# A change to a kernel

A Trainium2 kernel in raw Bass. Each change is traced through the code before it is run; then its result is given, and at the end why.

## The inputs

From the reference program:

~~~python
kernel_name = 'mk_decoder_preln_d1_seqx_r8_14d6cb'
~~~

The reference program's inputs, by name, type and shape:

~~~text
x: float32 [8, 128, 256]
ctx_2048: float32 [8, 128, 256]
L0_attn_W_dq: float32 [256, 128]
L0_attn_W_uq: float32 [128, 224]
L0_attn_W_qr: float32 [128, 32]
L0_attn_W_dkv: float32 [256, 170]
L0_attn_W_ukv: float32 [170, 480]
L0_attn_W_kr: float32 [256, 32]
L0_attn_W_o: float32 [256, 256]
L0_attn_q_ln_w: float32 [128]
L0_attn_q_ln_b: float32 [128]
L0_attn_kv_ln_w: float32 [170]
L0_attn_kv_ln_b: float32 [170]
L0_xattn_Wh: float32 [2, 128, 128]
L0_xattn_wg_w: float32 [256, 256]
L0_xattn_wo_w: float32 [256, 256]
L0_xattn_gn_gamma: float32 [256]
L0_xattn_gn_beta: float32 [256]
L0_ffn_gate_w: float32 [16, 256]
L0_ffn_w_gate_up: float32 [16, 256, 352]
L0_ffn_w_down: float32 [16, 176, 256]
L0_ffn_shared_gate_up: float32 [256, 704]
L0_ffn_shared_down: float32 [352, 256]
~~~

## The kernel

This version passes the check below. Parts that the changes do not touch are left out, as marked.

~~~python
import numpy as np
import concourse.bass as bass
from concourse import mybir
from contextlib import ExitStack
T = 128
B = 8
D = 256
KD = D // 128
H, DH = 16, 16
HN = 14
NOPE = HN * DH
ROPE = (H - HN) * DH
QP = D // 2
KP = 2 * D // 3
KPH = KP // 2
MW = QP + KP + 2 * ROPE
QW = D + ROPE
CH = 4
NC = H // CH
HD = 128
XH = D // HD
E = 16
# ... lines 23 to 28 stand in the diff
MASKED = -1e30
VB = 8 * 2 * DH + DH
DUMMY = SLOTS
RB = 4
PAIRS = B // 2
C_ID, C_ROPE, C_HEAD, C_DECAY = 0, 128, 128 + 4 * DH, 128 + 4 * DH + 8
C_IOTA = C_DECAY + XH * T
C_N = C_IOTA + E
R_THR, R_LOW, R_BLK, R_SLOT, R_TOK, R_DUMMY = (int(v) for v in np.cumsum([0, B, E * E, BLOCKS, T, 2 * B]))
R_RING = R_DUMMY + BLOCKS
R_N = R_RING + RB
def constants():
    c = np.zeros((128, C_N), np.float32)
# ... lines 42 to 71 left out
def decoder_layer(nc, x, x_t, ctx_in, table, table_b, table_r, w_m, w_q, w_kv, w_out, ln_q, ln_kv, wh, wh_t, wg, wo, gn,
# ... lines 73 to 76 left out
    with ctx:
        def sb(name, shape, dt=f32):
            return ctx.enter_context(nc.sbuf_tensor(name, shape, dt))
        def sem(name):
            return ctx.enter_context(nc.semaphore(name))
# ... lines 82 to 85 left out
        idf = tab[:, C_ID:C_ID + 128]
# ... lines 87 to 103 left out
        sgu_s = sb("sgu_s", [128, KD, 2 * SI])
        x_s = sb("x_s", [128, B, D])
# ... lines 106 to 118 left out
        v_s = sb("v_s", [128, 3, 2, VB])
# ... lines 120 to 146 left out
        bank = [ctx.enter_context(nc.psum_tensor(f"bank{i}", [128, 512], f32)) for i in range(8)]
        NX = 3
        XPARTS = [(0, 1), (1, 3), (3, 8)]
        ld_x = [sem(f"ld_x{i}") for i in range(NX)]
        (ld_table, ld_table_b, ld_w_m, ld_w_q, ld_w_kv, ld_ln, ld_w_out, ld_ctx0, ld_ctx1, ld_wh, ld_wh_t,
         ld_wg_wo, ld_gate, ld_shared, ld_gate_up, ld_down) = [sem(n) for n in (
            "ld_table ld_table_b ld_w_m ld_w_q ld_w_kv ld_ln ld_w_out ld_ctx0 ld_ctx1 ld_wh ld_wh_t ld_wg_wo ld_gate "
            "ld_shared ld_gate_up ld_down").split()]
        ld_table_r, ld_identity, ld_x_t = sem("ld_table_r"), sem("ld_identity"), sem("ld_x_t")
        pe_w_mean, dve_centred, dve_latents = sem("pe_w_mean"), sem("dve_centred"), sem("dve_latents")
        dve_block_hot, act_block_numbers, dve_block_numbers = sem("dve_block_hot"), sem("act_block_numbers"), sem("dve_block_numbers")
        set_ones, set_pool, set_mean = sem("set_ones"), sem("set_pool"), sem("set_mean")
        (pe_x_T, pe_latents, pe_latents_T, pe_keys_values, pe_queries, pe_qk_T, pe_scores, pe_probs_T,
         pe_weighed, pe_rden_T, pe_attn_out, pe_x1_T, pe_cross_scores) = [sem(n) for n in (
            "pe_x_T pe_latents pe_latents_T pe_keys_values pe_queries pe_qk_T pe_scores pe_probs_T pe_weighed "
            "pe_rden_T pe_attn_out pe_x1_T pe_cross_scores").split()]
        pe_gates, act_gates = sem("pe_gates"), sem("act_gates")
        pe_wh_square, pe_ctx_keys, pe_ctx_values = sem("pe_wh_square"), sem("pe_ctx_keys"), sem("pe_ctx_values")
        chain = sem("chain")
        (dve_x_var, dve_x_normed, dve_queries, dve_qk_T, dve_row_max, dve_x1, dve_x1_var,
         dve_x1_normed, dve_latents_var, dve_latents_normed, dve_attn_normed, dve_rden) = [sem(n) for n in (
            "dve_x_var dve_x_normed dve_queries dve_qk_T dve_row_max dve_x1 dve_x1_var dve_x1_normed "
            "dve_latents_var dve_latents_normed dve_attn_normed dve_rden").split()]
        (act_exp, act_keys_values, act_rden_T, act_x_T, act_probs_T, act_x1_T,
         act_latents, act_wh_square, act_ctx_keys, act_ctx_values) = [sem(n) for n in (
            "act_exp act_keys_values act_rden_T act_x_T act_probs_T act_x1_T "
            "act_latents act_wh_square act_ctx_keys act_ctx_values").split()]
        (pool_x_rstd, pool_latents_rstd, pool_x1_rstd, pool_rden_spread) = [sem(n) for n in (
            "pool_x_rstd pool_latents_rstd pool_x1_rstd pool_rden_spread").split()]
        (dve_decayed, pe_mix, dve_mix_var, pool_mix_rstd, dve_mix_normed, pe_mix_T, act_mix_T,
         pool_gated, pe_cross_out, dve_x2_var, pool_x2_rstd, dve_ffn_in, pe_ffn_in_T, act_ffn_in_T,
         pe_logits) = [sem(n) for n in (
            "dve_decayed pe_mix dve_mix_var pool_mix_rstd dve_mix_normed pe_mix_T act_mix_T pool_gated "
            "pe_cross_out dve_x2_var pool_x2_rstd dve_ffn_in pe_ffn_in_T act_ffn_in_T pe_logits").split()]
        dve_x2, pe_shared_up = sem("dve_x2"), sem("pe_shared_up")
# ... lines 182 to 191 stand in the diff
         pe_expert_down, dve_expert_out) = [sem(n) for n in (
            "pe_block_T dve_block_T pe_expert_up act_expert_silu dve_hidden pe_hidden_T act_hidden_T "
            "pe_expert_down dve_expert_out").split()]
        dma_token_outputs = [sem(f"dma_token_outputs{i}") for i in range(B)]
        dve_ring = sem("dve_ring")
        dve_first_sum, dve_second_sum, dma_out = sem("dve_first_sum"), sem("dve_second_sum"), sem("dma_out")
        def carve(t, cols):
            flat, at = t
            t[1] = at + cols
            return flat[:, at:at + cols]
        prr = [pr_s[:].rearrange("p r h t -> p (r h t)"), 0]
        ptr = [prT[:].rearrange("p r h t -> p (r h t)"), 0]
        qtr = [qkT[:].rearrange("p r h t -> p (r h t)"), 0]
# ... lines 205 to 216 left out
        xfT = ck_s
        lg = carve(qtr, B * E).rearrange("p (t e) -> p t e", t=B)
        ex = carve(qtr, B * E).rearrange("p (t e) -> p t e", t=B)
        prob = carve(qtr, B * E).rearrange("p (t e) -> p t e", t=B)
        s8 = sb("s8", [128, 8, B])
        oh = carve(qtr, 2 * B * E).rearrange("p (k t e) -> p k t e", k=2, t=B)
        t128 = carve(qtr, 2 * B * E).rearrange("p (k t e) -> p k t e", k=2, t=B)
        ohp = carve(qkr, 2 * B * E).rearrange("p (k t e) -> p k t e", k=2, t=B)
        mb = sb("mb", [128, B, E], bf16)
        cmp = carve(qkr, E * E).rearrange("p (a b) -> p a b", a=E)
        nb = sb("nb", [128, 3, E])
        posi = sb("posi", [128, 3, 2 * B], i32)
        posf = sb("posf", [128, 3, 2 * B])
        bcmp = carve(qkr, BLOCKS * E)[0:1, :].rearrange("p (a b) -> p a b", a=BLOCKS)
# ... lines 231 to 241 stand in the diff
        hot = carve(qxr, B * T).bitcast(bf16).rearrange("p (n t) -> p n t", n=2 * B)
        num = carve(qxr, 2 * B * BLOCKS).rearrange("p (n b) -> p n b", n=2 * B)
        num_b = carve(qxr, 2 * B * BLOCKS).bitcast(bf16).rearrange("p (f n b) -> p f n b", f=2, n=2 * B)
        bx = carve(qxr, RB * D).rearrange("p (r n) -> p r n", r=RB)
        yg = [half.rearrange("p (r k d) -> p r k d", r=B // 2, k=2) for half in
              (cv_s[:].rearrange("p b h e -> p (b h e)"), x1_s[:].rearrange("p b d -> p (b d)"))]
        yg = [yg[t // (B // 2)][:, t % (B // 2)] for t in range(B)]
        bs = carve(prr, 2 * I).rearrange("p (r n) -> p r n", r=2)
        bh = carve(prr, 2 * I).rearrange("p (r n) -> p r n", r=2)
        bhT = carve(ptr, 4 * T)[0:IH, :].rearrange("p (r k t) -> p r k t", r=2, k=2)
        idx = ptr[0][:, ptr[1]:].bitcast(i32)[:, 0:2 * BLOCKS].rearrange("p (k b) -> p k b", k=2)
        ids = ptr[0][:, ptr[1] + 64:ptr[1] + 64 + 4 * BLOCKS].rearrange("p (k b) -> p k b", k=4)
        def xpart(b):
# ... lines 255 to 257 left out
        def _(sp):
            xv = x.rearrange("b p d -> p b d")
            sp.dma_start(x_s[:, 0:1, :], xv[:, 0:1, :]).then_inc(ld_x[0], 16)
            sp.dma_start(wm_s[:], w_m.rearrange("(k p) n -> p k n", p=128)).then_inc(ld_w_m, 16)
            sp.dma_start(x_s[:, 1:3, :], xv[:, 1:3, :]).then_inc(ld_x[1], 16)
# ... lines 263 to 268 left out
            sp.dma_start(x_s[:, 3:8, :], xv[:, 3:8, :]).then_inc(ld_x[2], 16)
# ... lines 270 to 274 left out
            sp.dma_start(sgu_s[:], s_gu_d.rearrange("(k p) n -> p k n", p=128)).then_inc(ld_shared, 16)
# ... lines 276 to 288 left out
            sp.dma_start(sdn_s[:, 0:2, :], s_dn_d[0:256, :].rearrange("(k p) n -> p k n", p=128)).then_inc(ld_shared, 16)
            sp.dma_start(sdn_s[0:SI - 256, 2, :], s_dn_d[256:SI, :]).then_inc(ld_shared, 16)
            for q in range(PAIRS):
# ... lines 292 to 305 left out
        def _(pool):
            nc.gpsimd.memset(halfpow[:], -0.5).then_inc(set_pool, 1)
            nc.gpsimd.memset(v_s[:], 0.0).then_inc(set_pool, 1)
# ... lines 309 to 360 left out
            pool.wait_ge(dma_ffn_in, 16 * PAIRS)
# ... lines 362 to 374 left out
        def _(pe):
            mm, tr = nc.tensor.matmul, nc.tensor.transpose
            def front_transpose(b):
# ... lines 378 to 380 left out
                for k in range(KD):
                    last = tr(bank[5][:, k * T:(k + 1) * T], xh[:, b % 2, k * 128:(k + 1) * 128], idf)
                last.then_inc(pe_x_T, 1)
            def front_project(b):
# ... lines 385 to 391 left out
                for k in range(KD):
                    last = mm(latent_bank(b)[:, 0:MW], xT[:, b, k, :] if b < 2 else xTr[:, k, b - 2, :], wm_s[:, k, :],
                              start=k == 0, stop=k == KD - 1)
                last.then_inc(pe_latents, 1)
            def weight_mean():
                pe.wait_ge(set_mean, 1)
                for k in range(KD):
                    last = mm(bank[2][:, 0:MW], mean_w[:], wm_s[:, k, :], start=k == 0, stop=k == KD - 1)
                last.then_inc(pe_w_mean, 1)
            def latent_transpose(b):
                pe.wait_ge(dve_latents_normed, b + 1)
                tr(latent_bank(b)[:, 0:T], lat[:, b % 2, 0:QP], idf)
                for k in range(2):
                    last = tr(latent_bank(b)[0:KPH, (k + 1) * T:(k + 2) * T],
                              lat[:, b % 2, QP + k * KPH:QP + (k + 1) * KPH], idf)
                last.then_inc(pe_latents_T, 1)
            def keys_values(b):
# ... lines 409 to 415 left out
                for k in range(2):
                    last = mm(bank[3][:, 0:NOPE + D], ckvT[:, b % 2, k, :], wkv_s[:, k, :], start=k == 0, stop=k == 1)
                last.then_inc(pe_keys_values, 1)
                mm(latent_bank(b)[:, 0:QW], cqT[:, b % 2, :], wq_s[:], start=True, stop=True).then_inc(pe_queries, 1)
            def qk_transpose(b):
# ... lines 421 to 428 left out
                for k in range(4):
                    last = tr(qk_bank(b)[:, k * T:(k + 1) * T], qk[:, b % 2, k * 128:(k + 1) * 128], idf)
                last.then_inc(pe_qk_T, 1)
            def mask(b, r):
                if b:
                    pe.wait_ge(act_exp, NC * (b - 1) + r + 1)
                mm(score_bank(r)[:].rearrange("p (h k) -> p h k", h=CH), idb, maskb.unsqueeze(1).to_broadcast([128, CH, T]),
                   start=True, stop=False, skip_group_check=True)
            def scores(b):
                pe.wait_ge(dve_qk_T, b + 1)
                for g in range(2):
                    for r in range(NC):
                        rows = slice(32 * r, 32 * r + 32)
                        last = mm(score_bank(r)[:, g * 2 * T:(g + 1) * 2 * T].rearrange("p (h k) -> p h k", h=2),
# ... lines 443 to 445 left out
            def prob_transpose(n):
# ... lines 447 to 449 left out
                for h in range(CH):
                    last = tr(bank[2][:, h * T:(h + 1) * T], pr_s[:, n % 2, h, :], idf)
                last.then_inc(pe_probs_T, 1)
            def weigh_values(n):
# ... lines 454 to 458 left out
                for h in range(CH):
                    v0 = (4 * half + h) * 2 * DH
                    v0 = VB - DH + v0 if par else v0
                    last = mm(bank[6][2 * DH * h:2 * DH * (h + 1), half * T:(half + 1) * T],
                              v_s[:, b % 3].rearrange("p a n -> p (a n)")[:, v0:v0 + 2 * DH], prT[:, n % 2, h, :],
# ... lines 464 to 467 left out
            def rden_transpose(b):
                pe.wait_ge(pool_rden_spread, b + 1)
                for k in range(KD):
                    last = tr(bank[6][:, (KD + k) * T:(KD + k + 1) * T],
                              rdx[:, k * T:(k + 1) * T], idf)
                last.then_inc(pe_rden_T, 1)
            def out_project(b):
# ... lines 475 to 480 left out
                for k in range(KD):
                    last = mm(out_bank(b)[:, 0:D], oT[:, b % 2, k, :], wout_s[:, k, :], start=k == 0, stop=k == KD - 1)
                last.then_inc(pe_attn_out, 1)
            def cross_transpose(b):
                pe.wait_ge(dve_x1_normed, b + 1)
                pe.wait_ge(act_keys_values, min(b + 4, B))
                for k in range(KD):
                    last = tr(out_bank(b)[:, k * T:(k + 1) * T], xb[:, b % 2, k * 128:(k + 1) * 128], idf)
                last.then_inc(pe_x1_T, 1)
            def cross_scores(b):
# ... lines 491 to 493 left out
                for h in range(XH):
                    last = mm(bank[7][:, h * T:(h + 1) * T], ck_s[:, h, b, :], qx_s[:, b, XH + h, :],
                              start=b == 0 and h == 0, stop=b == B - 1, skip_group_check=True)
                last.then_inc(pe_cross_scores, 1)
            def wh_square():
                pe.wait_ge(ld_wh_t, 16)
                for h in range(XH):
                    last = mm(bank[7][:, h * HD:(h + 1) * HD], wht_s[:, h, :], wht_s[:, h, :], start=True, stop=True)
                last.then_inc(pe_wh_square, 1)
            def ctx_keys(g, h):
# ... lines 504 to 507 left out
                mm(ctx_key_bank(g, h)[:].rearrange("p (j t) -> p j t", j=4), whm_s[:, h, :], cT[:, h, 4 * g:4 * g + 4, :],
                   start=True, stop=True).then_inc(pe_ctx_keys, 1)
            def ctx_values(g, j):
# ... lines 511 to 515 left out
                for u in range(2):
                    for h in range(XH):
                        last = mm(ctx_value_bank(g, j)[:, u * D + h * HD:u * D + (h + 1) * HD],
                                  cT[:, h, 4 * g + 2 * j + u, :], wh_s[:, h, :], start=True, stop=True)
                last.then_inc(pe_ctx_values, 1)
            def gates(q, m):
# ... lines 522 to 524 left out
                for k in range(KD):
                    last = mm(bank[4][:, 2 * m * T:2 * (m + 1) * T], wg_s[:, k, m * 128:(m + 1) * 128],
# ... lines 527 to 621 left out
            def cross_mix(q):
                pe.wait_ge(dve_decayed, 1)
                o = bank[mix_bank[q]][:].rearrange("p (b h e) -> p b h e", b=2, h=XH)
                for h in range(XH):
                    last = mm(o[:, :, h, :], aT[:, h, :], cv_s[:, 2 * q:2 * q + 2, h, :],
                              start=h == 0, stop=h == XH - 1, skip_group_check=True)
                last.then_inc(pe_mix, 1)
            def mix_transpose(q):
# ... lines 630 to 632 left out
                for b in range(2):
                    for k in range(KD):
                        last = tr(bank[2][:, (2 * k + b) * T:(2 * k + b + 1) * T],
                                  yh[q % 2][:, b, k * 128:(k + 1) * 128], idf)
                last.then_inc(pe_mix_T, 1)
            def cross_out(q):
                pe.wait_ge(pool_gated, q + 1)
                if q >= 2:
                    pe.wait_ge(dve_x2, q - 1)
                for b in range(2):
                    for k in range(KD):
                        last = mm(bank[cross_bank[q % 2]][:, b * D:(b + 1) * D], zT[q % 2][:, k, b, :], wo_s[:, k, :],
                                  start=b == 0 and k == 0, stop=b == 1 and k == KD - 1, skip_group_check=True)
                last.then_inc(pe_cross_out, 1)
            def ffn_transpose(q):
                pe.wait_ge(dve_ffn_in, q + 1)
                if q >= 1:
                    pe.wait_ge(act_ffn_in_T, q)
                for b in range(2):
                    for k in range(KD):
                        last = tr(bank[4][:, (2 * k + b) * T:(2 * k + b + 1) * T],
                                  x1_s[:, 2 * q + b, k * 128:(k + 1) * 128], idf)
                last.then_inc(pe_ffn_in_T, 1)
            def router(q):
                pe.wait_ge(act_ffn_in_T, q + 1)
                for b in (2 * q, 2 * q + 1):
                    for k in range(KD):
# ... lines 660 to 691 stand in the diff
                pe.wait_ge(set_ones, 1)
                rank = bank[2][:, 0:B * E]
                for t in range(B - 1):
                    mm(rank[:, (t + 1) * E:].rearrange("p (t e) -> p t e", e=E), onesb[:],
                       mb[:, t:t + 1, :].to_broadcast([128, B - 1 - t, E]), start=t == 0, stop=False,
                       skip_group_check=True)
                mm(rank, trib, mb[:].rearrange("p t e -> p (t e)"), start=False, stop=True, skip_group_check=True)
                for t in range(B):
                    last = mm(bank[2][:, B * E:(B + 1) * E], onesb[:], mb[:, t, :], start=t == 0, stop=t == B - 1)
                last.then_inc(pe_counts, 1)
            def slot_table():
                pe.wait_ge(dve_slot_hot, 1)
                pe.wait_ge(dve_block_numbers, 1)
                pe.wait_ge(act_block_numbers, 1)
                for k in range(2):
                    for t in range(B):
                        for f in range(2):
                            last = mm(bank[5][:, k * BLOCKS:(k + 1) * BLOCKS], hot[:, k * B + t, :],
                                      num_b[:, f, k * B + t, :], start=t == 0 and f == 0, stop=t == B - 1 and f == 1)
                last.then_inc(pe_slot_table, 1)
            def block_transpose(slot, nth, i):
# ... lines 713 to 715 left out
                for k in range(KD):
                    last = tr(bank[6 + slot % 2][:, k * T:(k + 1) * T], bx[:, slot, k * 128:(k + 1) * 128], idf)
                last.then_inc(pe_block_T, 1)
            def hidden_transpose(i, par):
# ... lines 720 to 722 left out
                for k in range(2):
                    last = tr(bank[1][0:IH, k * T:(k + 1) * T], bh[:, par, k * IH:(k + 1) * IH], idf)
                last.then_inc(pe_hidden_T, 1)
            def expert_up(i, par, e):
# ... lines 727 to 729 left out
                for k in range(KD):
                    last = mm(bank[2 + par][:, 0:2 * I], bxT[:, par, k, :], gu_s[:, k, bass.ds(e, 1), :],
                              start=k == 0, stop=k == KD - 1)
                last.then_inc(pe_expert_up, 1)
            def expert_down(i, par, e):
                pe.wait_ge(act_hidden_T, i + 1)
                for k in range(2):
                    last = mm(bank[4 + par][:, 0:D], bhT[:, par, k, :], dn_s[:, k, bass.ds(e, 1), :],
# ... lines 738 to 740 left out
            def read_expert(i, slot):
                pe.reg_load(expert_reg[slot], bei[0:1, bass.ds(i, 1)])
            def expert(slot):
                return pe.snap(expert_reg[slot], min_val=0, max_val=E - 1)
            def step(i, j, nth):
# ... lines 746 to 748 left out
                read_expert(i + 1, (j + 3) % RB)
                hidden_transpose(i - 1, 1 - par)
                expert_down(i - 2, par, expert(j % RB))
            pe.wait_ge(ld_gate, 16)
            for q in range(PAIRS):
                cross_mix(q)
            gates(3, 1)
            mix_transpose(0)
            mix_transpose(1)
            cross_out(0)
            mix_transpose(2)
            cross_out(1)
            mix_transpose(3)
            cross_out(2)
            pe.wait_ge(act_gates, PAIRS)
# ... lines 764 to 801 stand in the diff
            for nth in range(FULL):
                for j in range(RB):
                    step(nth * RB + (j + 2), j, nth)
            for i in range(RB * FULL + 2, BLOCKS - 1):
                step(i, i - 2 - RB * FULL, FULL)
            i = BLOCKS - 1
# ... lines 808 to 817 stand in the diff
            def exps(n):
                act.wait_ge(dve_row_max, n + 1)
                if n >= 2:
                    act.wait_ge(pe_probs_T, n - 1)
                if n >= 2 * NC and n % NC == 0:
                    act.wait_ge(dve_rden, n // NC - 1)
                for h in range(CH):
                    d0 = n % NC // 2 * 8 + 2 * h + n % 2
                    last = nc.scalar.activation(pr_s[:, n % 2, h, :], score_bank(n)[:, h * T:(h + 1) * T], ACT.Exp,
                                                bias=mx[:, n % 4, h:h + 1], accum_out=den[:, n // NC % 2, d0:d0 + 1])
                last.then_inc(act_exp, 1)
            def kv_out(b):
                act.wait_ge(pe_keys_values, b + 1)
# ... lines 831 to 834 left out
                copy(qk[:, b % 2, D:D + NOPE], bank[3][:, 0:NOPE])
                copy(v_s[:, b % 3, :, 0:VB - DH].rearrange("p a (h e) -> p a h e", h=8)[:, :, :, 0:DH],
                     bank[3][:, NOPE:NOPE + D].rearrange("p (a h d) -> p a h d", a=2, h=8)).then_inc(act_keys_values, 1)
            def rdT_out(b):
# ... lines 839 to 841 left out
                copy(rdT, bank[6][:, KD * T:2 * KD * T]).then_inc(act_rden_T, 1)
            def xT_out(b):
                act.wait_ge(pe_x_T, b + 1)
                copy(xT[:, b % 2, :, :].rearrange("p k t -> p (k t)"), bank[5][:, 0:D]).then_inc(act_x_T, 1)
            def prT_out(n):
# ... lines 847 to 849 left out
                copy(prT[:, n % 2, :, :].rearrange("p k t -> p (k t)"), bank[2][:]).then_inc(act_probs_T, 1)
            def x1T_out(b):
                act.wait_ge(pe_x1_T, b + 1)
                copy(qx_s[:, b, XH:XH + KD, :].rearrange("p k t -> p (k t)"),
# ... lines 854 to 865 left out
            def wh_square_out():
                act.wait_ge(pe_wh_square, 1)
                copy(whm_s.rearrange("p h n -> p (h n)"), bank[7][:, 0:XH * HD]).then_inc(act_wh_square, 1)
            def ctx_keys_out(g, h):
                act.wait_ge(pe_ctx_keys, XH * g + h + 1)
                copy(ck_s[:, h, 4 * g:4 * g + 4, :].rearrange("p j t -> p (j t)"), ctx_key_bank(g, h)[:]).then_inc(act_ctx_keys, 1)
            def ctx_values_out(g, j):
                act.wait_ge(pe_ctx_values, 2 * g + j + 1)
                copy(cv_s[:, 4 * g + 2 * j:4 * g + 2 * j + 2, :, :].rearrange("p j h t -> p (j h t)"),
# ... lines 875 to 925 left out
            x1T_out(B - 2)
            x1T_out(B - 1)
            gates_out(3)
            def yT_out(q):
                act.wait_ge(pe_mix_T, q + 1)
                if q >= 2:
                    act.wait_ge(pool_gated, q - 1)
                for k in range(KD):
                    last = nc.scalar.activation(yT[q % 2][:, k, :, :].rearrange("p b t -> p (b t)"),
                                                bank[2][:, 2 * k * T:2 * (k + 1) * T],
                                                ACT.Identity, scale=gn_s[:, k, 0:1], bias=gn_s[:, k, 1:2])
                last.then_inc(act_mix_T, 1)
# ... lines 938 to 954 stand in the diff
            yT_out(0)
            yT_out(1)
            yT_out(2)
# ... lines 958 to 977 stand in the diff
                    act.wait_ge(dve_hidden, i - 1)
                nc.scalar.activation(bs[:, par, :], bank[2 + par][:, 0:I], ACT.Silu).then_inc(act_expert_silu, 1)
            def hT_out(i, par, first=False):
                act.wait_ge(pe_hidden_T, i + 1)
                if not first:
                    act.wait_ge(pe_expert_down, i - 1)
                copy(bhT[:, par, :, :].rearrange("p k t -> p (k t)"), bank[1][0:IH, 0:2 * T]).then_inc(act_hidden_T, 1)
            silu(0, 0, True)
            hT_out(0, 0, True)
            silu(1, 1, True)
            hT_out(1, 1, True)
# ... lines 989 to 994 stand in the diff
        @block.vector
        def _(dve):
            V = nc.vector
            count = [0]
            def link(ins):
                count[0] += 1
                ins.then_inc(chain, 1)
                dve.wait_ge(chain, count[0])
            def variance(kind, b, src, eps, done):
                link(V.bn_stats(st[:, 0, :], src))
                link(V.bn_aggr(ag[:, kind, b % 2, :], st[:, 0, :]))
                V.tensor_scalar_add(ve[:, kind, b % 2, :], ag[:, kind, b % 2, 1:2], eps).then_inc(done, 1)
            def normalize(kind, b, o, src):
                return V.tensor_scalar(o, src, ag[:, kind, b % 2, 0:1], rs[:, kind, b % 2, :], ALU.subtract, ALU.mult)
            def x_variance(b):
                dve.wait_ge(ld_x[xpart(b)], 16)
                if b < 2:
                    variance(LX, b, x_s[:, b, :], LN_EPS, dve_x_var)
                else:
                    link(V.bn_stats(st[:, 0, :], x_s[:, b, :]))
                    link(V.bn_aggr(ag[:, LX, b % 2, :], st[:, 0, :]))
                    V.tensor_scalar_add(ve2[:, b % 2, 2:3], ag[:, LX, b % 2, 1:2], LN_EPS).then_inc(dve_x_var, 1)
            def x_normalize(b):
                dve.wait_ge(pool_x_rstd, b + 1)
                normalize(LX, b, xh[:, b % 2, :], x_s[:, b, :]).then_inc(dve_x_normed, 1)
# ... lines 1020 to 1035 left out
            def rope(which, src, dst, done, scale=None):
# ... lines 1037 to 1042 left out
                V.tensor_tensor(dst, t[:, 0:ROPE], t[:, ROPE:2 * ROPE], ALU.add).then_inc(done, 1)
# ... lines 1044 to 1049 left out
            def latent_variance(b):
# ... lines 1051 to 1057 left out
                else:
                    dve.wait_ge(dve_x_var, b + 1)
                    V.scalar_tensor_tensor(ve2[:, b % 2, 0:2], ve2[:, b % 2, 2:3].to_broadcast([128, 2]), LN_EPS,
                                           ag2[:, b % 2, :, 1], ALU.mult, ALU.add).then_inc(dve_latents_var, 1)
# ... lines 1062 to 1071 left out
            def latents_out(b):
                dve.wait_ge(pe_latents_T, b + 1)
                dve.wait_ge(pe_queries, b - 1)
                V.tensor_scalar(cqT[:, b % 2, :], latent_bank(b)[:, 0:T], lnq_s[:, 0:1], lnq_s[:, 1:2], ALU.mult, ALU.add)
                for k in range(2):
                    last = V.tensor_scalar(ckvT[:, b % 2, k, :], latent_bank(b)[0:KPH, (k + 1) * T:(k + 2) * T],
                                           lnkv_s[:, k, 0:1], lnkv_s[:, k, 1:2], ALU.mult, ALU.add)
# ... lines 1079 to 1094 left out
            def residual_attention(b):
                dve.wait_ge(pe_attn_out, b + 1)
                V.tensor_tensor(x1_s[:, b, :], bank[3 if b < B - 1 else 0][:, 0:D], x_s[:, b, :], ALU.add).then_inc(dve_x1, 1)
# ... lines 1098 to 1171 left out
                dve.wait_ge(pool_mix_rstd, q + 1)
                if q >= 2:
                    dve.wait_ge(pe_mix_T, q - 1)
                normalize_pair(MIX, q, yh[q % 2][:], mixed(q)).then_inc(dve_mix_normed, 1)
            def ffn_variance(q):
                dve.wait_ge(pe_cross_out, q + 1)
                V.tensor_tensor(x_s[:, 2 * q:2 * q + 2, :].rearrange("p b d -> p (b d)"), bank[cross_bank[q % 2]][:],
                                x1_s[:, 2 * q:2 * q + 2, :].rearrange("p b d -> p (b d)"), ALU.add).then_inc(dve_x2, 1)
                dve.wait_ge(dve_x2, q + 1)
                if q >= 2:
                    dve.wait_ge(dve_ffn_in, q - 1)
                variance_pair(FFN, q, x_s[:, 2 * q:2 * q + 2, :], LN_EPS, dve_x2_var)
# ... lines 1184 to 1199 stand in the diff
            mix_normalize(1)
            mix_variance(2)
            mix_variance(3)
            mix_normalize(2)
            mix_normalize(3)
            ffn_variance(0)
            ffn_variance(1)
            ffn_normalize(0)
            ffn_variance(2)
            ffn_normalize(1)
            ffn_variance(3)
            ffn_normalize(2)
            ffn_normalize(3)
# ... lines 1213 to 1219 stand in the diff
            V.tensor_tensor(lg, logits, wide(s8[:, 4, :]), ALU.subtract).then_inc(dve_logits, 1)
            dve.wait_ge(act_router_exp, 1)
            link(V.reduce_sum(s8[:, 5, :], ex, AX.X))
            link(V.reciprocal(s8[:, 6, :], s8[:, 5, :]))
            link(V.tensor_tensor(prob, ex, wide(s8[:, 6, :]), ALU.mult))
            def best(k):
                link(V.reduce_max(top_w[k], prob, AX.X))
                link(V.tensor_tensor(t128[:, 0], prob, wide(top_w[k]), ALU.is_lt))
                link(V.scalar_tensor_tensor(t128[:, 1], t128[:, 0], float(E), iota, ALU.mult, ALU.add))
# ... lines 1229 to 1240 stand in the diff
            link(V.tensor_tensor(c, bank[2][:, B * E:(B + 1) * E].unsqueeze(2).to_broadcast([128, E, B]),
                                 tabr[:, R_THR:R_THR + B].unsqueeze(1).to_broadcast([128, E, B]), ALU.is_gt))
            link(V.reduce_sum(nb[:, 0, :], c, AX.X))
            link(V.tensor_tensor(cmp, nb[:, 0, :].unsqueeze(1).to_broadcast([128, E, E]),
# ... lines 1245 to 1251 stand in the diff
            link(V.reduce_sum(posf[:, 0, :], ohp.rearrange("p k t e -> p (k t) e"), AX.X))
            link(V.tensor_copy(posi[:, 0, :], posf[:, 0, :]))
# ... lines 1254 to 1261 stand in the diff
            V.tensor_tensor(num_b[:, 0].rearrange("p (k t) b -> p k t b", k=2), num.rearrange("p (k t) b -> p k t b", k=2),
                            tabr[:, R_TOK:R_TOK + B].unsqueeze(1).unsqueeze(3).to_broadcast([128, 2, B, BLOCKS]),
# ... lines 1264 to 1271 stand in the diff
            V.tensor_scalar_add(bei[:], be[:, 0, :], -1.0).then_inc(dve_block_experts, 1)
            link(V.tensor_scalar(be[:, 1, 0:RB], tabr[0:1, R_RING:R_RING + RB], nb[0:1, 0, E - 1:E], nb[0:1, 1, E - 1:E],
                                 ALU.add, ALU.add))
            link(V.tensor_copy(ring_i[:], be[:, 1, 0:RB]))
            link(V.tensor_single_scalar(ring_i[:], ring_i[:], RB.bit_length() - 1, op=ALU.logical_shift_right))
            V.tensor_single_scalar(ring_i[:], ring_i[:], 4, op=ALU.logical_shift_left).then_inc(dve_ring, 1)
            dve.wait_ge(pe_slot_table, 1)
            best_n, second_n = bank[5][:, 0:BLOCKS], bank[5][:, BLOCKS:2 * BLOCKS]
            link(V.tensor_copy(ids[:, 0, :], second_n))
            link(V.tensor_tensor(ids[:, 1, :], best_n, ids[:, 0, :], ALU.add))
            link(V.tensor_scalar(ids[:, 2, :], ids[:, 0, :], 0.0, float(B * T), ALU.is_gt, ALU.mult))
            V.tensor_scalar(idx[:, 0, :], ids[:, 1, :], -1.0, 0.0, ALU.add, ALU.max)
            link(V.scalar_tensor_tensor(ids[:, 3, :], ids[:, 1, :], 0.0, tabr[:, R_DUMMY:R_DUMMY + BLOCKS],
# ... lines 1285 to 1294 stand in the diff
                    dve.wait_ge(pe_expert_up, i - 1)
                V.tensor_copy(bxT[:, par, :, :].rearrange("p k t -> p (k t)"), bank[6 + par][:, 0:D]).then_inc(dve_block_T, 1)
            def h_mul(i, par, first=False):
                dve.wait_ge(act_expert_silu, i + 1)
                if not first:
                    dve.wait_ge(pe_hidden_T, i - 1)
                V.tensor_tensor(bh[:, par, :], bank[2 + par][:, I:2 * I], bs[:, par, :], ALU.mult).then_inc(dve_hidden, 1)
            def y_out(i, par, slot, nth):
                dve.wait_ge(pe_expert_down, i + 1)
                if not (isinstance(i, int) and i < RB):
# ... lines 1305 to 1310 stand in the diff
            h_mul(1, 1, True)
            for i in range(2, RB + 2):
                bT_out(i + 1, (i + 1) % 2)
                y_out(i - 2, i % 2, i - 2, 0)
                h_mul(i, i % 2)
            FULL = (BLOCKS - 3 - RB) // RB
            for n in range(FULL):
                for j in range(RB):
                    i = n * RB + (j + RB + 2)
                    bT_out(i + 1, (j + 1) % 2)
                    y_out(i - 2, j % 2, j, n + 1)
                    h_mul(i, j % 2)
            for i in range(RB * (FULL + 1) + 2, BLOCKS + 2):
                if i + 1 < BLOCKS:
                    bT_out(i + 1, (i + 1) % 2)
# ... lines 1326 to 1333 stand in the diff
                        V.scalar_tensor_tensor(x_s[:, u, :], yg[u][:, k, :], top_w[k][:, u:u + 1], x_s[:, u, :],
                                               ALU.mult, ALU.add).then_inc(dve_second_sum if k else dve_first_sum, 1)
def kernel(**inputs):
    import numpy as _np
    import concourse.bacc as _bacc
    from concourse import mybir as _mybir
    from concourse.bass_utils import run_bass_kernel_spmd as _run
    g = {k: _np.asarray(v) for k, v in inputs.items()}
    def by_quadrant(w):
        lead = w.shape[0]
        return w.reshape(lead, 2, 2, 2, 2, DH)
    def swapped(w):
        return w.reshape(w.shape[0], -1, 2, DH // 2)[:, :, ::-1, :].reshape(w.shape)
# ... lines 1347 to 1382 left out
~~~

## The check

Each version is built for the chip and then run in the instruction-level simulator with its race detector on. The run must end, and the outputs must be finite and agree with the reference within bounds. A version can fail by a data race, a semaphore race, a deadlock, NaN or inf, wrong values, a read of memory that it has not written, or a refusal by the build. The simulator fills memory that was never written with NaN and refuses most reads of bytes that still belong to an earlier tile.

## Change 1, to the kernel above

~~~diff
--- before.py
+++ after.py
@@ -23,6 +23,7 @@
 I = 176
 IH = I // 2
 SI = 2 * I
+SC = 3
 SLOTS = 2 * B * T
 BLOCKS = (SLOTS + E * (T - 1)) // T
 LN_EPS, GN_EPS = 1e-5, 1e-3
@@ -182,10 +183,8 @@
         (dve_logits, act_router_exp, dve_top2, pe_counts, dve_block_experts) = [sem(n) for n in (
             "dve_logits act_router_exp dve_top2 pe_counts dve_block_experts").split()]
         dve_slot_hot, pe_slot_table, dve_rows, dma_ffn_in = [sem(n) for n in "dve_slot_hot pe_slot_table dve_rows dma_ffn_in".split()]
-        (pe_shared_gate, act_shared_silu, dve_shared_hidden, pe_shared_T, act_shared_T, pe_shared_down,
-         dve_shared_added) = [sem(n) for n in (
-            "pe_shared_gate act_shared_silu dve_shared_hidden pe_shared_T act_shared_T pe_shared_down "
-            "dve_shared_added").split()]
+        act_shared_silu, dve_shared_hidden, pe_shared_down, dve_shared_added = [sem(n) for n in (
+            "act_shared_silu dve_shared_hidden pe_shared_down dve_shared_added").split()]
         dma_gathered = [sem(f"dma_gathered{i}") for i in range(RB)]
         dma_scattered = [sem(f"dma_scattered{i}") for i in range(RB)]
         (pe_block_T, dve_block_T, pe_expert_up, act_expert_silu, dve_hidden, pe_hidden_T, act_hidden_T,
@@ -231,11 +230,12 @@
         be = sb("be", [1, 2, BLOCKS])
         ring_i = sb("ring_i", [1, RB], i32)
         bei = sb("bei", [1, BLOCKS], i32)
-        shared_bank = [(6, 7), (3, 1)]
+        shared_bank = lambda q, c: bank[((6, 7, 1) if q < PAIRS - 1 else (0, 7, 6))[c]]
+        shared_out = lambda q: (0, 3, 0, 0)[q]
+        shared_rows = lambda c: min(128, SI - 128 * c)
         spare = [kbd[:].rearrange("p a g h t -> p (a g h t)"), 0]
-        sg = carve(spare, 2 * SI).rearrange("p (r n) -> p r n", r=2)
-        sh = v_s[:].rearrange("p a b n -> p (a b n)")[:, 0:2 * SI].rearrange("p (r n) -> p r n", r=2)
-        shT = sb("shT", [128, 2, 3, T])
+        sg = carve(spare, SC * 2 * T).rearrange("p (c n) -> p c n", c=SC)
+        shT = v_s[:].rearrange("p a b n -> p (a b n)")[:, 0:2 * SC * 2 * T].rearrange("p (r c n) -> p r c n", r=2, c=SC)
         sdn_s = sb("sdn_s", [128, 3, D])
         by = sb("by", [128, RB, D])
         qxr = [qx_s[:].rearrange("p b k t -> p (b k t)"), 0]
@@ -660,32 +660,28 @@
                         last = mm(bank[5][:, b * E:(b + 1) * E], xfT[:, k, b, :], gate_s[:, k, :],
                                   start=k == 0, stop=k == KD - 1)
                 last.then_inc(pe_logits, 1)
-            def shared_gate(b):
-                pe.wait_ge(act_ffn_in_T, b // 2 + 1)
-                pe.wait_ge(dve_shared_hidden, b - 1) if b >= 2 else pe.wait_ge(dve_x2, (b + 1) * PAIRS // 2)
-                for k in range(KD):
-                    last = mm(bank[shared_bank[b % 2][0]][:, 0:SI], xfT[:, k, b, :], sgu_s[:, k, 0:SI],
-                              start=k == 0, stop=k == KD - 1)
-                last.then_inc(pe_shared_gate, 1)
-            def shared_up(b):
-                for k in range(KD):
-                    last = mm(bank[shared_bank[b % 2][1]][:, 0:SI], xfT[:, k, b, :], sgu_s[:, k, SI:2 * SI],
-                              start=k == 0, stop=k == KD - 1)
+            def shared_up(q, c):
+                n, r = SC * q + c, shared_rows(c)
+                pe.wait_ge(act_ffn_in_T, q + 1)
+                if q == PAIRS - 1 and c == 0:
+                    pe.wait_ge(dve_shared_added, PAIRS - 1)
+                elif q:
+                    pe.wait_ge(dve_shared_hidden, n - SC + 1)
+                for j in range(2):
+                    for k in range(KD):
+                        last = mm(shared_bank(q, c)[0:r, 2 * j * T:2 * (j + 1) * T],
+                                  sgu_s[:, k, j * SI + c * 128:j * SI + c * 128 + r],
+                                  xfT[:, k, 2 * q:2 * q + 2, :].rearrange("p b t -> p (b t)"), start=k == 0, stop=k == KD - 1)
                 last.then_inc(pe_shared_up, 1)
-            def shared_transpose(b):
-                pe.wait_ge(dve_shared_hidden, b + 1)
-                pe.wait_ge(act_shared_T, b) if b else pe.wait_ge(act_ffn_in_T, PAIRS)
-                for k in range(3):
-                    r = min(128, SI - k * 128)
-                    last = tr(bank[4][0:r, k * T:(k + 1) * T], sh[:, b % 2, k * 128:k * 128 + r], idf)
-                last.then_inc(pe_shared_T, 1)
-            def shared_down(b):
-                pe.wait_ge(act_shared_T, b + 1)
-                if b >= 1:
-                    pe.wait_ge(dve_shared_added, b)
-                for k in range(3):
-                    r = min(128, SI - k * 128)
-                    last = mm(bank[0][:, 0:D], shT[0:r, b % 2, k, :], sdn_s[0:r, k, :], start=k == 0, stop=k == 2)
+            def shared_down(q):
+                pe.wait_ge(dve_shared_hidden, SC * (q + 1))
+                if q >= 2:
+                    pe.wait_ge(dve_shared_added, q - 1 if q < PAIRS - 1 else q)
+                for b in range(2):
+                    for c in range(SC):
+                        r = shared_rows(c)
+                        last = mm(bank[shared_out(q)][:, b * D:(b + 1) * D], shT[0:r, q % 2, c, b * T:(b + 1) * T],
+                                  sdn_s[0:r, c, :], start=c == 0, stop=c == SC - 1)
                 last.then_inc(pe_shared_down, 1)
             def count_pairs():
                 pe.wait_ge(dve_top2, 1)
@@ -764,38 +760,39 @@
             ffn_transpose(0)
             cross_out(3)
             pe.wait_ge(ld_shared, 48)
-            shared_gate(0)
+            shared_up(0, 0)
             ffn_transpose(1)
             router(0)
-            shared_up(0)
             ffn_transpose(2)
             router(1)
             ffn_transpose(3)
-            shared_gate(1)
             router(2)
             router(3)
-            for b in range(B):
-                shared_transpose(b)
-                if b + 1 < B:
-                    shared_up(b + 1)
-                if b == 1:
-                    count_pairs()
-                if b == B - 1:
-                    pe.wait_ge(dve_block_experts, 1)
-                    read_expert(0, 0)
-                    read_expert(1, 1)
-                shared_down(b)
-                if b == 3:
-                    slot_table()
-                if b + 2 < B:
-                    shared_gate(b + 2)
+            shared_up(0, 1)
+            shared_up(0, 2)
+            shared_up(1, 0)
+            count_pairs()
+            shared_up(1, 1)
+            shared_down(0)
+            shared_up(1, 2)
+            shared_up(2, 0)
+            slot_table()
+            shared_up(2, 1)
+            shared_up(2, 2)
+            pe.wait_ge(dve_block_experts, 1)
+            read_expert(0, 0)
+            read_expert(1, 1)
+            shared_down(1)
             read_expert(2, 2)
+            pe.wait_ge(dve_shared_hidden, 2 * SC + 1)
             block_transpose(0, 0, 0)
+            shared_down(2)
             block_transpose(1, 0, 1)
             pe.wait_ge(ld_gate_up, 16 * 8)
             pe.wait_ge(ld_down, 16 * 4)
             expert_up(0, 0, expert(0))
             block_transpose(2, 0, 2)
+            pe.wait_ge(dve_shared_added, 2)
             expert_up(1, 1, expert(1))
             hidden_transpose(0, 0)
             FULL = (BLOCKS - 3) // RB
@@ -808,10 +805,14 @@
             expert_up(i, i % 2, expert(i % RB))
             hidden_transpose(i - 1, 1 - i % 2)
             expert_down(i - 2, i % 2, expert((i - 2) % RB))
+            shared_up(PAIRS - 1, 0)
             hidden_transpose(i, i % 2)
             expert_down(i - 1, 1 - i % 2, expert((i - 1) % RB))
+            shared_up(PAIRS - 1, 1)
             pe.wait_ge(dve_expert_out, i - 1)
             expert_down(i, i % 2, expert(i % RB))
+            shared_up(PAIRS - 1, 2)
+            shared_down(PAIRS - 1)
         @block.scalar
         def _(act):
             copy = lambda o, i: nc.scalar.activation(o, i, ACT.Copy)
@@ -938,17 +939,12 @@
             def xfT_out(q):
                 act.wait_ge(pe_ffn_in_T, q + 1)
                 copy(xfT[:, :, 2 * q:2 * q + 2, :], bank[4][:].rearrange("p (k b t) -> p k b t", k=KD, b=2)).then_inc(act_ffn_in_T, 1)
-            def shared_silu(b):
-                act.wait_ge(pe_shared_gate, b + 1)
-                if b >= 2:
-                    act.wait_ge(dve_shared_hidden, b - 1)
-                nc.scalar.activation(sg[:, b % 2, :], bank[shared_bank[b % 2][0]][:, 0:SI], ACT.Silu).then_inc(act_shared_silu, 1)
-            def shT_out(b):
-                act.wait_ge(pe_shared_T, b + 1)
-                if b >= 2:
-                    act.wait_ge(pe_shared_down, b - 1)
-                copy(shT[:, b % 2, 0:2, :].rearrange("p k t -> p (k t)"), bank[4][:, 0:2 * T])
-                copy(shT[0:SI - 256, b % 2, 2, :], bank[4][0:SI - 256, 2 * T:3 * T]).then_inc(act_shared_T, 1)
+            def shared_silu(q, c):
+                n, r = SC * q + c, shared_rows(c)
+                act.wait_ge(pe_shared_up, n + 1)
+                if q:
+                    act.wait_ge(dve_shared_hidden, n - SC + 1)
+                nc.scalar.activation(sg[0:r, c, :], shared_bank(q, c)[0:r, 0:2 * T], ACT.Silu).then_inc(act_shared_silu, 1)
             def block_numbers():
                 act.wait_ge(dve_block_hot, 1)
                 nc.scalar.activation(num_b[:, 1], num, ACT.Copy, scale=tabr[:, R_TOK + B:R_TOK + B + 1]).then_inc(act_block_numbers, 1)
@@ -958,20 +954,18 @@
             yT_out(3)
             xfT_out(0)
             xfT_out(1)
-            shared_silu(0)
             xfT_out(2)
             xfT_out(3)
             act.wait_ge(dve_logits, 1)
             nc.scalar.activation(ex, lg, ACT.Exp).then_inc(act_router_exp, 1)
-            shT_out(0)
-            shared_silu(1)
-            for b in range(B):
-                if b >= 1:
-                    shT_out(b)
-                if b == 2:
-                    block_numbers()
-                if b + 2 < B:
-                    shared_silu(b + 2)
+            for c in range(SC):
+                shared_silu(0, c)
+            shared_silu(1, 0)
+            shared_silu(1, 1)
+            block_numbers()
+            shared_silu(1, 2)
+            for c in range(SC):
+                shared_silu(2, c)
             def silu(i, par, first=False):
                 act.wait_ge(pe_expert_up, i + 1)
                 if not first:
@@ -989,6 +983,8 @@
             for i in range(2, BLOCKS):
                 silu(i, i % 2)
                 hT_out(i, i % 2)
+            for c in range(SC):
+                shared_silu(PAIRS - 1, c)
             for t in range(B):
                 act.wait_ge(dve_second_sum, t + 1)
                 act.dma_start(out[t, :, :], x_s[:, t, :]).then_inc(dma_out, 16)
@@ -1184,16 +1180,17 @@
             def ffn_normalize(q):
                 dve.wait_ge(pool_x2_rstd, q + 1)
                 normalize_pair(FFN, q, x1_s[:, 2 * q:2 * q + 2, :], x_s[:, 2 * q:2 * q + 2, :]).then_inc(dve_ffn_in, 1)
-            def shared_mul(b):
-                dve.wait_ge(act_shared_silu, b + 1)
-                dve.wait_ge(pe_shared_up, b + 1)
-                if b >= 2:
-                    dve.wait_ge(pe_shared_T, b - 1)
-                V.tensor_tensor(sh[:, b % 2, :], bank[shared_bank[b % 2][1]][:, 0:SI], sg[:, b % 2, :],
+            def shared_mul(q, c):
+                n, r = SC * q + c, shared_rows(c)
+                dve.wait_ge(act_shared_silu, n + 1)
+                if q >= 2:
+                    dve.wait_ge(pe_shared_down, q - 1)
+                V.tensor_tensor(shT[0:r, q % 2, c, :], shared_bank(q, c)[0:r, 2 * T:4 * T], sg[0:r, c, :],
                                 ALU.mult).then_inc(dve_shared_hidden, 1)
-            def shared_add(b):
-                dve.wait_ge(pe_shared_down, b + 1)
-                V.tensor_tensor(x_s[:, b, :], bank[0][:, 0:D], x_s[:, b, :], ALU.add).then_inc(dve_shared_added, 1)
+            def shared_add(q):
+                dve.wait_ge(pe_shared_down, q + 1)
+                pair = x_s[:, 2 * q:2 * q + 2, :].rearrange("p b d -> p (b d)")
+                V.tensor_tensor(pair, bank[shared_out(q)][:], pair, ALU.add).then_inc(dve_shared_added, 1)
             mix_variance(0)
             mix_variance(1)
             mix_normalize(0)
@@ -1213,7 +1210,6 @@
             iota = tab[:, C_IOTA:C_IOTA + E].unsqueeze(1).to_broadcast([128, B, E])
             wide = lambda s: s.unsqueeze(2).to_broadcast([128, B, E])
             top_w, top_i = [s8[:, 0, :], s8[:, 1, :]], [s8[:, 2, :], s8[:, 3, :]]
-            shared_mul(0)
             dve.wait_ge(pe_logits, PAIRS)
             logits = bank[5][:, 0:B * E].rearrange("p (t e) -> p t e", e=E)
             link(V.reduce_max(s8[:, 4, :], logits, AX.X))
@@ -1229,12 +1225,12 @@
                 link(V.tensor_reduce(top_i[k], t128[:, 1], op=ALU.min, axis=AX.X))
                 link(V.tensor_tensor(oh[:, k], iota, wide(top_i[k]), ALU.is_equal))
             best(0)
-            shared_mul(1)
+            shared_mul(0, 0)
             link(V.scalar_tensor_tensor(prob, oh[:, 0], -2.0, prob, ALU.mult, ALU.add))
             best(1)
             V.tensor_tensor(mb[:], oh[:, 0], oh[:, 1], ALU.add).then_inc(dve_top2, 1)
-            shared_add(0)
-            shared_mul(2)
+            shared_mul(0, 1)
+            shared_mul(0, 2)
             dve.wait_ge(pe_counts, 1)
             dve.wait_ge(ld_table_r, 16)
             c = cmp[:, :, 0:B]
@@ -1245,7 +1241,7 @@
                                  tabr[:, R_LOW:R_LOW + E * E].rearrange("p (a b) -> p a b", a=E), ALU.mult))
             link(V.reduce_sum(nb[:, 1, :], cmp, AX.X))
             link(V.tensor_scalar_mul(nb[:, 2, :], nb[:, 1, :], float(T)))
-            shared_add(1)
+            shared_mul(1, 0)
             link(V.tensor_tensor(t128[:, 0], bank[2][:, 0:B * E].rearrange("p (t e) -> p t e", e=E),
                                  nb[:, 2, :].unsqueeze(1).to_broadcast([128, B, E]), ALU.add))
             link(V.tensor_tensor(ohp, t128[:, 0:1].to_broadcast([128, 2, B, E]), oh, ALU.mult))
@@ -1254,8 +1250,7 @@
             V.tensor_single_scalar(posi[:, 1, :], posi[:, 0, :], T - 1, op=ALU.bitwise_and)
             link(V.tensor_single_scalar(posi[:, 2, :], posi[:, 0, :], T.bit_length() - 1, op=ALU.logical_shift_right))
             link(V.tensor_copy(posf[:, 1:3, :], posi[:, 1:3, :]))
-            shared_mul(3)
-            shared_add(2)
+            shared_mul(1, 1)
             V.tensor_tensor(num, tabr[:, R_BLK:R_BLK + BLOCKS].unsqueeze(1).to_broadcast([128, 2 * B, BLOCKS]),
                                  posf[:, 2, :].unsqueeze(2).to_broadcast([128, 2 * B, BLOCKS]), ALU.is_equal).then_inc(dve_block_hot, 1)
             dve.wait_ge(dve_block_hot, 1)
@@ -1264,8 +1259,7 @@
                             ALU.mult).then_inc(dve_block_numbers, 1)
             V.tensor_tensor(hot, tabr[:, R_SLOT:R_SLOT + T].unsqueeze(1).to_broadcast([128, 2 * B, T]),
                             posf[:, 1, :].unsqueeze(2).to_broadcast([128, 2 * B, T]), ALU.is_equal).then_inc(dve_slot_hot, 1)
-            shared_mul(4)
-            shared_add(3)
+            shared_mul(1, 2)
             link(V.tensor_tensor(bcmp, nb[0:1, 1, :].unsqueeze(1).to_broadcast([1, BLOCKS, E]),
                                  tabr[0:1, R_BLK:R_BLK + BLOCKS].unsqueeze(2).to_broadcast([1, BLOCKS, E]), ALU.is_le))
             link(V.reduce_sum(be[:, 0, :], bcmp, AX.X))
@@ -1285,10 +1279,10 @@
                                         ALU.is_equal, ALU.mult))
             link(V.tensor_tensor(ids[:, 3, :], ids[:, 3, :], ids[:, 2, :], ALU.add))
             V.scalar_tensor_tensor(idx[:, 1, :], ids[:, 3, :], -1.0, ids[:, 1, :], ALU.add, ALU.add).then_inc(dve_rows, 1)
-            for b in range(5, B):
-                shared_mul(b)
-                shared_add(b - 1)
-            shared_add(B - 1)
+            shared_add(0)
+            for c in range(SC):
+                shared_mul(2, c)
+            shared_add(1)
             def bT_out(i, par, first=False):
                 dve.wait_ge(pe_block_T, i + 1)
                 if not first:
@@ -1305,6 +1299,7 @@
                     dve.wait_ge(dma_scattered[slot], 16 * nth)
                 V.tensor_copy(by[:, slot, :], bank[4 + par][:, 0:D]).then_inc(dve_expert_out, 1)
             bT_out(0, 0, True)
+            shared_add(2)
             bT_out(1, 1, True)
             h_mul(0, 0, True)
             bT_out(2, 0)
@@ -1326,8 +1321,12 @@
                 if i < BLOCKS:
                     h_mul(i, i % 2)
                 y_out(i - 2, i % 2, (i - 2) % RB, (i - 2) // RB)
-            dve.wait_ge(dve_shared_added, B)
             for t in range(0, B, 2):
+                if t < B - 2:
+                    shared_mul(PAIRS - 1, t // 2)
+                else:
+                    shared_add(PAIRS - 1)
+                dve.wait_ge(dve_shared_added, t // 2 + 1)
                 for k in range(2):
                     for u in (t, t + 1):
                         dve.wait_ge(dve_first_sum, u + 1) if k else dve.wait_ge(dma_token_outputs[u], 16)
~~~

### Trace

1. Hunks in order.
 - Constants: SC=3.
 - Semaphores: pe_shared_gate, pe_shared_T and act_shared_T go. act_shared_silu, dve_shared_hidden, pe_shared_down and dve_shared_added stay, as does pe_shared_up.
 - Buffers: `shared_bank(q,c)` gives 6,7,1 (q=3: 0,7,6) and `shared_out` gives 0,3,0,0. sg is [128,3,256] in kbd, and shT is [128,2,3,256] in v_s.
 - PE: shared_up(q,c) computes gate and up transposed, and shared_down(q) handles a pair. The order is rewritten and q=3 moves to the tail.
 - ACT: shared_silu(q,c) replaces the old silu and shT_out, with q=3 after the expert loop.
 - DVE: shared_mul(q,c) and shared_add(q) are placed anew, with q=3 inside the final loop.

2. Sizes. VB = 8*32+16 = 272, so v_s has 3*2*272 = 1632 columns per partition. shT takes 2*3*256 = 1536 and fits. sg takes 768 columns, up from 704, of kbd. The shape of kbd is not printed. Its axes a,g,h,t with the score layout (two g, two h, T=128, double buffer) suggest 1024. No other carve of `spare` is printed. The separate shT tensor is gone, so space shrinks.

3. Operands. SI=352, so rows are 128,128,96. The weight slice for j=1,c=2 is columns 352+256 to 704, the end of sgu_s. The moving operand is 256 wide and the output is [r,256] at columns 0 or 256 of one 2 KiB bank. j=0 finishes both k before j=1 starts. Does the second start hurt the first half? The Trainium skill's PSUM page says first_mm clears bits and not data, and the j=0 sum is closed. In shared_down, b=0 closes all three c before b=1. `shT[0:r]` and `sdn_s[0:r, c]` use 96 rows for c=2, exactly the rows written and loaded. ld_shared at 48 covers three DMAs of 16.

4. Values. Silu reads columns 0:256 (gate) and the multiply reads `2 * T:4 * T` (up). The result is hidden by token, already the stationary layout that down needs, so dropping the transposes is right. Column b*T of shT is token block 2q+b, matching `xfT[:, k, 2 * q:2 * q + 2, :]`. The output b*D matches the x_s pair.

5. First use of the banks. The old gate waited for dve_x2. What replaces it for bank 6? shared_up(0,0) follows cross_out(3), which waits dve_x2>=2 (q-1) and pool_gated>=4. The old threshold for bank 6 was also 2, and the old up(0) used bank 7 under it. Bank 1 was waited at dve_x2>=4. shared_up(0,2) stands behind router(3), which waits act_ffn_in_T>=4. That needs pe_ffn_in_T 4, dve_ffn_in 4 and so dve_x2 4. Banks 0 and 3 are first written after the same point, so that gap closes.

6. Reuse for q=1,2. n=3: hidden>=1 (mul 0,0, bank 6). n=5: >=3 (bank 1). n=8: >=6. Each value names the previous multiply of the same c, which itself followed silu on that bank. sg[c] has the same wait on ACT. shT slot 0 at q=2 waits pe_shared_down>=1, and slot 1 at q=3 waits >=2. Slots at q=0,1 overwrite v_s after silu, which needs pe_shared_up, behind every weigh_values on the PE. The tensor engine page says matmuls complete in program order.

7. Deadlock walk.
 - PE: U10 needs hidden 1. DVE does it after best(0), needing silu 1 from U00. ACT reaches that after Exp, which needs logits.
 - count_pairs needs top2, which DVE issues after best(1), with no wait on U11.
 - U11 needs hidden 2, D0 needs 3, U12 needs 3 and U20 needs 4. M10 needs silu 4 from U10, and it comes after pe_counts, already issued.
 - slot_table needs block_numbers from ACT. ACT stands after silu(1,1), and U11 precedes slot_table.
 - M11 precedes block_hot, and M12 needs silu(1,2), after block_numbers, with U12 done. No cycle.
 - U22 needs hidden 6 (M12). D1 needs 6. dve_block_experts follows M12.
 - DVE passes pe_slot_table, then A0 (down 1, done), M20..M22 (U20..U22 done) and A1 (down 2, done).

8. Start of the experts. Block transpose 0 writes bank 6. `pe.wait_ge(dve_shared_hidden, 2 * SC + 1)` is 7, so M20 has read bank 6. D2 waits hidden 9 and added>=1 (A0 read bank 0), so transpose 1 on bank 7 and hidden_transpose(0) on bank 1 are safe. expert_up(1) writes bank 3, where D1's result sits. `pe.wait_ge(dve_shared_added, 2)` covers it. DVE runs A1, bT0, A2, bT1. A2 needs D2, which follows transpose 0 and does not need bT0 itself, so this holds. Bank 4 loses its transposes, and expert_down(0) comes after act_ffn_in_T 4 was waited.

9. The tail. BLOCKS = (2048+2032)//128 = 31 and FULL=7, so i=30. U30 writes bank 0 with added>=3, so A2 has read it. U31 writes bank 7 with hidden>=8, which is long stale. Who protects block 29's transpose? PE already issued expert_up(29), which consumes bxT made by bT_out(29). Its wait line lies in the omitted part. Bank 6 holds block 30, and expert_up(30) likewise precedes U32. Bank 1, in use by hidden_transpose, is avoided. D3 writes bank 0 after hidden 12 and added 3, hence after M30's read.

10. Tail progress. ACT runs silu(3,c) after hT_out(30). DVE reaches M30 after y_out(30), M31 at t=2 and M32 at t=4. Between them it waits only on token DMAs, which depend on scatters and not on D3. U32 and D3 follow expert_down(30). At t=6 A3 waits down 4, satisfied by D3, which follows M32. ACT's output DMAs come after silu(3,2) and no silu waits for them.

11. Sums. `dve.wait_ge(dve_shared_added, t // 2 + 1)` gives 1,2,3,4 before the pair's first sum, so the read of x_s follows its add. Every multiply count: 9 before the experts plus 3, matching 12. Adds: 4.

12. Lifetimes now stretched to the end: xfT (ck_s) blocks 6 and 7, sgu_s, sdn_s, v_s slot 1, kbd. yg uses cv_s and x1_s, bx uses qx_s, bs/bh use pr_s and bhT/idx use prT. None is ck_s, v_s or kbd. The home of bxT is not printed, so it stays unverified.

13. Engine rules. DVE reads one PSUM operand and one SBUF operand, both from partition 0. ACT reads a single PSUM bank. In each bank silu precedes the multiply through act_shared_silu, so the two engines do not read it together.

14. Weighing: no printed line gives a fault. The riskiest access is expert_up(1) into bank 3 beside shared_add(1), closed by `pe.wait_ge(dve_shared_added, 2)`. Next is the late read of xfT, which rests on no omitted alias of ck_s. The forecast is a pass.

Verdict before the run: it passes the check (chance of passing: 84 in 100).

### Result

The version passed the check. It also gave the right result on a Trainium2 chip.

## Why change 1 passed

A near version failed with a data race:

~~~text
PsumBankConflict: PSUM bank conflict (core 0): PE WRITE(bank6) and the earlier DVE READ(bank6) both use PSUM bank 6, partitions 0-31, and nothing orders them: the earlier instruction is DVE instruction #372 and engine PE is only synchronized with DVE instructions through #370.
Prior Instruction I-4375 : DVE TensorTensor wait:S[pe_shared_down]>=1 out=[dt.float32@v_s_set:[[1632, 128], [1, 256]]] in=[dt.float32@bank6_set+256:[[512, 128], [1, 256]], dt.float32@kbd_set:[[1024, 128], [1, 256]]] op=AluOpType.mult  update:S[dve_shared_hidden]++1
[cut]
~~~

From that version to this one:

~~~diff
--- before.py
+++ after.py
@@ -785,4 +785,5 @@
             shared_down(1)
             read_expert(2, 2)
+            pe.wait_ge(dve_shared_hidden, 2 * SC + 1)
             block_transpose(0, 0, 0)
             shared_down(2)
~~~

The weakest place is bank 6 at the start of the expert blocks. `shared_mul(2, 0)` reads its columns 256 to 511 late, after the slot table and `shared_add(0)`, while PE goes on to `block_transpose(0, 0, 0)`, which writes `bank[6 + slot % 2]`, bank 6. The earlier waits reach only `SC * (q + 1)` = 6 for `shared_down(1)`, so they say nothing of the seventh multiply. The line `pe.wait_ge(dve_shared_hidden, 2 * SC + 1)` asks for 7, which is that multiply.

Without it the near version fails on that pair. The message's prior instruction waits `S[pe_shared_down]>=1`, reads `bank6_set+256` and writes slot 0 of `v_s_set`: `shared_mul(2, 0)`. It is DVE #372, while PE is ordered only through #370. That edge likely comes by way of the gather that follows `dve_rows`. The PE write is cut from the message; by the code it is likely the block transpose.

The rule is the message's bank conflict, and the Trainium skill's PSUM page also asks for a semaphore guard by bank and quadrant. Bank 7 and bank 1 are covered next, since `shared_down(2)` waits for 9 before their new writers.

The trace in hindsight. The forecast was right. Step 8 decided it: it quotes the wait for 7 and ties it to the bank 6 read. Step 14 ranks bank 3 as riskiest, yet the near version broke at bank 6.

Step 10 is false in "Between them it waits only on token DMAs": DVE also waits there on `dve_shared_added`, `dve_first_sum`, `act_shared_silu` and `pe_shared_down`. All can be met, so its conclusion stands.

Step 2's guess of 1024 columns for kbd is settled by the message's `kbd_set:[[1024, 128]`, and 1632 for v_s likewise. Step 9 leaned on an omitted wait in `expert_up`, and step 12 left bxT's home open; the pass shows no clash there.

To carry over. When work that reads a PSUM bank late is interleaved with a new writer of that bank on another engine, count the semaphore value that names the last read and check that the writer's engine waits for that value, not for an earlier one.
